# A change to a kernel

A Trainium2 kernel in raw Bass. Each change is traced through the code before it is run; then its result is given, and at the end why.

## The inputs

The reference program's inputs, by name, type and shape:

~~~text
x: float32 [128, 32, 256]
ctx_1024: float32 [128, 257, 256]
mask_1x1xSxS2_bk0: bool [1, 1, 32, 257]
L0_xattn_Wq: float32 [256, 256]
L0_xattn_bq: float32 [256]
L0_xattn_Wk: float32 [256, 256]
L0_xattn_bk: float32 [256]
L0_xattn_Wv: float32 [256, 256]
L0_xattn_bv: float32 [256]
L0_xattn_Wo: float32 [256, 256]
L0_xattn_bo: float32 [256]
L0_attn_W_in: float32 [256, 1024]
L0_attn_b_in: float32 [1024]
L0_attn_conv_w: float32 [512, 1, 4]
L0_attn_conv_b: float32 [512]
L0_attn_A: float32 [512, 16]
L0_attn_C: float32 [512, 16]
L0_attn_Dp: float32 [512]
L0_attn_W_out: float32 [512, 256]
L0_attn_b_out: float32 [256]
L0_ffn_gate_w: float32 [16, 256]
L0_ffn_e_bias: float32 [16]
L0_ffn_gate_proj: float32 [16, 128, 256]
L0_ffn_up_proj: float32 [16, 128, 256]
L0_ffn_down_proj: float32 [16, 256, 128]
L0_ffn_shared_gate_w: float32 [128, 256]
L0_ffn_shared_up_w: float32 [128, 256]
L0_ffn_shared_down_w: float32 [256, 128]
~~~

## The kernel

This version passes the check below. Parts that the changes do not touch are left out, as marked.

~~~python
import concourse.bass as bass
from concourse import mybir
from concourse.alu_op_type import AluOpType as ALU
from contextlib import ExitStack
F32 = mybir.dt.float32
F32R = mybir.dt.float32r
ACT = mybir.ActivationFunctionType
AX = mybir.AxisListType.X
P = 128
BATCH, SEQ, DM = 128, 32, 256
KEYS = 257
HEADS, DK = 16, 16
TOK = BATCH * SEQ
NT = TOK // P
CH = DM // P
BLK = 512
NB = TOK // BLK
TPB = BLK // P
BPB = BLK // SEQ
# ... lines 20 to 29 left out
PAIRS = BATCH // 2
PK = 2 * KEYS
WIN = 258
K_UNITS = tuple((lo, cols, o) for lo, cols in ((0, WIN), (WIN, PK - WIN)) for o in range(CH))
def wait(eng, sem, count):
    if isinstance(count, int) and count <= 0:
        return
    eng.wait_ge(sem, count)
# ... lines 38 to 52 left out
def split_matmul(nc, out, lhs, rhs, start, stop, **kw):
    nc.tensor.matmul(out, lhs[0], rhs[0], start=start, stop=False, **kw)
    nc.tensor.matmul(out, lhs[1], rhs[0], start=False, stop=False, **kw)
    return nc.tensor.matmul(out, lhs[0], rhs[1], start=False, stop=stop, **kw)
class Mem:
    def __init__(self, nc, ctx, tag):
        self.nc, self.ctx, self.tag = nc, ctx, tag
    def sb(self, name, shape, dt=F32):
        return self.ctx.enter_context(self.nc.sbuf_tensor(f"{self.tag}_{name}", shape, dt))
    def ps(self, name, shape=(P, 512)):
        return self.ctx.enter_context(self.nc.psum_tensor(f"{self.tag}_{name}", list(shape), F32))
    def sem(self, name):
        return self.ctx.enter_context(self.nc.semaphore(f"{self.tag}_{name}"))
def inverse_deviation(nc, m, c):
    ve, sd = m.sb("ve", [P, NT]), m.sb("sd", [P, NT])
    var_ready, sqrt_ready, rstd_ready = m.sem("var_ready"), m.sem("sqrt_ready"), m.sem("rstd_ready")
    def on_dve(dve):
        nc.vector.tensor_scalar(ve[:, :], c["mv"][:, :, 1], EPS, None, ALU.add).then_inc(var_ready, 1)
        dve.wait_ge(sqrt_ready, 1)
        nc.vector.reciprocal(c["rstd"][:, :], sd[:, :]).then_inc(rstd_ready, 1)
# ... lines 73 to 77 left out
class NormStage:
# ... lines 79 to 82 left out
    def normalise(self, dve, n):
        c = self.c
        wait(dve, self.tp_ready, n)
        for t in range(TPB):
            ti = n * TPB + t
            last = self.nc.vector.tensor_scalar(
                self.xn[:, t * DM:(t + 1) * DM], c["x_tok"][:, bass.ds(ti, 1), :].rearrange("p a d -> p (a d)"),
                c["mv"][:, bass.ds(ti, 1), 0], c["rstd"][:, bass.ds(ti, 1)], ALU.subtract, ALU.mult)
        last.then_inc(self.xn_ready, 1)
    def transposes(self, pe, n):
# ... lines 93 to 95 left out
        for ci in range(CH):
            for t in range(TPB):
                last = self.nc.tensor.transpose(self.tp[ci][:, t * P:(t + 1) * P],
                                                self.xn[:, t * DM + ci * P:t * DM + (ci + 1) * P],
# ... lines 100 to 106 left out
    def low(self, dve, n):
        for ci in range(CH):
            cols = bass.ds(n * BLK, BLK)
            dve.wait_ge(self.hi_ready, n * CH + ci + 1)
            self.nc.vector.tensor_tensor(self.xTl[:, ci, cols], self.tp[ci][:, :],
                                         self.xTh[:, ci, cols].bitcast(F32), ALU.subtract
# ... lines 113 to 115 left out
def set_up(nc, a, c):
    with ExitStack() as ctx:
        m = Mem(nc, ctx, "set")
        w_raw = m.sb("w_raw", [P, 3, CH, DM])
        mask_i = m.sb("mask_i", [P, KEYS], mybir.dt.int32)
        mask_f = m.sb("mask_f", [P, KEYS])
        keep = m.sb("keep", [P, 3])
        fours = m.sb("fours", [64, 16])
        stats = m.sb("stats", [P, NT, 6])
# ... lines 125 to 127 left out
        XT = NT // 4
# ... lines 129 to 137 left out
        def _(act):
# ... lines 139 to 142 left out
            act.dma_start(c["b_qk"][:, :, :], a["b_qk"]).then_inc(b_in, 16)
# ... lines 144 to 150 left out
        def _(pool):
# ... lines 152 to 161 left out
            for k, (tile, rows, n) in enumerate(((c["quarter"], SEQ, 4), (fours, 4, 16))):
# ... lines 163 to 173 left out
        def _(dve):
# ... lines 175 to 179 left out
            def mask():
                dve.wait_ge(mask_in, 16)
                ch.link(nc.vector.tensor_copy(mask_f[:, :], mask_i[:, :]))
                ch.link(nc.vector.tensor_scalar(c["mask_add"][:, :], mask_f[:, :], -NEG, NEG, ALU.mult, ALU.add))
                ch.link(nc.vector.reduce_sum(keep[:, 0:1], mask_f[:, :], AX))
                ch.link(nc.vector.reciprocal(keep[:, 1:2], keep[:, 0:1]))
                ch.link(nc.vector.tensor_scalar(keep[:, 2:3], keep[:, 1:2], 0.0, None, ALU.mult))
                ch.link(nc.vector.tensor_scalar(c["mask_add"][:, :], c["mask_add"][:, :], keep[:, 2:3], None, ALU.add))
                dve.wait_ge(made, 11)
                ch.link(nc.vector.tensor_reduce(c["query_of"][:, :],
                                                c["ident"][:, :].rearrange("p (k q) -> p q k", q=SEQ), AX, ALU.add))
# ... lines 191 to 202 left out
            dve.wait_ge(aggr, NT)
def queries(nc, a, c, xTh, xTl):
    with ExitStack() as ctx:
        m = Mem(nc, ctx, "q")
        qp = [m.ps(f"qp{i}") for i in range(2)]
        vp = m.ps("vp")
        rstd_dve, rstd_act = inverse_deviation(nc, m, c)
        norm = NormStage(nc, m, c, m.sb("xn", [P, TPB * DM]), [m.ps(f"tp{i}") for i in range(CH)], xTh, xTl)
        last_raw = m.sb("last_raw", [P, CH, BATCH])
        last_hi, last_lo = m.sb("last_hi", [P, CH, BATCH], F32R), m.sb("last_lo", [P, CH, BATCH], F32R)
        v_blk = m.sb("v_blk", [P, CH, PAIRS, 2, 2, 4])
        vw_sb = [m.sb(f"vw_sb{i}", [P, 2, DM]) for i in range(2)]
        wp = [m.ps(f"wp{i}") for i in range(2)]
        b_wide = m.sb("b_wide", [P, CH, P])
        S = {k: m.sem(k) for k in ("last_in", "ctx_in", "v_blk_ready", "last_hi_ready", "last_lo_ready", "v_ready",
                                   "wp_ready", "vw_ready", "vw_out0", "vw_out1", "b_wide_ready", "b_o_ready")}
# ... lines 219 to 221 left out
        def _(pe):
            norm.transposes(pe, 0)
            pe.wait_ge(S["last_lo_ready"], 1)
            for o in range(CH):
                for ci in range(CH):
                    split_matmul(nc, vp[:, o * P:(o + 1) * P], (c["wh"][:, 2, ci, o * P:(o + 1) * P],
# ... lines 228 to 230 left out
            for ci in range(CH):
                last = nc.tensor.matmul(vp[:, DM:], b_wide[:, ci, :], c["w_o"][:, ci, :], start=ci == 0,
                                        stop=ci == CH - 1)
            last.then_inc(S["v_ready"], 1)
            def block_of_queries(n):
                norm.ready(pe, n)
                cols = bass.ds(n * BLK, BLK)
                for o in range(CH):
                    wait(pe, biased_q, (n - 1) * CH + o + 1)
                    for ci in range(CH):
                        last = split_matmul(nc, qp[o][:, :], (c["wh"][:, 0, ci, o * P:(o + 1) * P],
                                                              c["wl"][:, 0, ci, o * P:(o + 1) * P]),
                                            (xTh[:, ci, cols], xTl[:, ci, cols]), ci == 0, ci == CH - 1)
                    last.then_inc(q_ready, 1)
            def values_out(i):
                pe.wait_ge(S["v_blk_ready"], CH * 2)
                wait(pe, S["vw_ready"], i - 1)
                for t in (2 * i, 2 * i + 1):
                    for o in range(CH):
                        last = nc.tensor.matmul(wp[i % 2][64 * o:64 * o + 64, (t % 2) * DM:(t % 2 + 1) * DM],
# ... lines 251 to 262 left out
        def _(act):
            def block_of_queries(n):
                for o in range(CH):
                    act.wait_ge(q_ready, n * CH + o + 1)
                    nc.scalar.activation(c["q"][:, o, bass.ds(n * BLK, BLK)], qp[o][:, :], ACT.Identity,
                                         bias=c["b_qk"][:, 0, o:o + 1]).then_inc(biased_q, 1)
# ... lines 269 to 284 left out
        def _(sp):
# ... lines 286 to 289 left out
            for i in range(NB):
                sp.wait_ge(S["vw_ready"], i + 1)
                for o in range(CH):
                    for h in range(2):
                        sp.dma_start(a["vw"].rearrange("(t h) (o r) n -> h o r t n", h=2, o=CH)[h, o, :, 2 * i:2 * i + 2, :],
# ... lines 295 to 298 left out
        def _(dve):
            rstd_dve(dve)
            norm.normalise(dve, 0)
            nc.vector.tensor_copy(b_wide[:, :, :], c["b_v"][:, :].unsqueeze(2).to_broadcast([P, CH, P])
# ... lines 303 to 311 left out
            for o in range(CH):
                for e in range(2):
                    heads = c["head_rows"][:, :].rearrange("p (i e) -> p e i", e=2)[:, e, :]
                    nc.vector.tensor_tensor(
                        v_blk[:, o, :, e, :, :],
                        vp[:, o * P:(o + 1) * P].rearrange("p (x b) -> p x b", b=2).unsqueeze(3).to_broadcast([P, PAIRS, 2, 4]),
                        heads.unsqueeze(1).unsqueeze(1).to_broadcast([P, PAIRS, 2, 4]), ALU.mult
                        ).then_inc(S["v_blk_ready"], 1)
            nc.vector.tensor_tensor(c["b_o"][:, :], vp[:, DM:], c["b_o"][:, :], ALU.add).then_inc(S["b_o_ready"], 1)
# ... lines 321 to 328 left out
        def _(pool):
            pool.wait_ge(S["b_o_ready"], 1)
            with pool.Fori(0, NB) as n:
                pool.wait_ge(norm.xn_ready, n + 1)
                xb = c["x_tok"][:, bass.ds(n * TPB, TPB), :]
                nc.gpsimd.tensor_tensor(xb, xb, c["b_o"][:, :].unsqueeze(1).to_broadcast([P, TPB, DM]), ALU.add
                                        ).then_inc(biased, 1)
            pool.wait_ge(biased, NB)
def attention(nc, a, c):
    with ExitStack() as ctx:
        m = Mem(nc, ctx, "at")
        ctx_raw = c["ctx_raw"]
        ctx_hi = [m.sb(f"ctx_hi{i}", [P, CH, PK], F32R) for i in range(2)]
# ... lines 342 to 349 stand in the diff
        inv = [m.sb(f"inv{i}", [P, 4]) for i in range(2)]
        q_now = [m.sb(f"q_now{i}", [P, CH, 2, SEQ]) for i in range(2)]
        pT = [m.sb(f"pT{i}", [P, 2, 512]) for i in range(2)]
        p_last = m.sb("p_last", [P, 4, 8])
        o_even = [m.sb(f"o_even{i}", [P, CH, SEQ]) for i in range(2)]
        oT = m.sb("oT", [P, CH, P])
# ... lines 356 to 365 stand in the diff
            "norm_ready", "t_ready", "t_last_ready", "pT0_ready", "pT1_ready",
            "av_ready", "oT_ready", "y_ready", "x_ready", "dve_chain")}
        block = ctx.enter_context(nc.Block())
        turn = [None]
        def arrived(eng, n, par):
            wait(eng, S[f"ctx_in{par}"], (n // 2 if isinstance(n, int) else turn[0] + 2 - par) * 16)
# ... lines 372 to 375 left out
        def load_vw(sp, t):
            wait(sp, S["y_ready"], t)
            for half in range(2):
                for o in range(CH):
                    sp.dma_start(vw[half * 32 + o * 16:half * 32 + o * 16 + 16, :],
                                 a["vw"][bass.ds(t, 1), o * 32 + half * 16:o * 32 + half * 16 + 16, :].rearrange(
                                     "a p n -> (a p) n")).then_inc(S["vw_in"], 16)
        @block.sync
        def _(sp):
            with sp.Fori(0, PAIRS // 2 - 1) as j:
                load(sp, sp.snap(j * 2 + 2), 0)
                load(sp, sp.snap(j * 2 + 3), 1)
                load_vw(sp, j)
            load_vw(sp, NT - 1)
        def pe_k(pe, n, par):
            pe.wait_ge(S["ctx_hi_ready"], n + 1)
# ... lines 392 to 425 stand in the diff
                pe.wait_ge(S["k123_ready"], n * 3 + 3)
                wait(pe, S["pT0_ready"], n * 2)
                wait(pe, S["pT1_ready"], n * 2)
            else:
                pe.wait_ge(S["masked"], n * 8 + 4)
            pe.wait_ge(S["q_ready"], n * 2 + b + 1)
            for o in range(CH):
                for i in range(4):
                    rows = slice(32 * i, 32 * i + 32)
                    q = q_now[b][rows, o, :, :].rearrange("p e q -> p (e q)")
                    last = nc.tensor.matmul(sc[i][64 * o:64 * o + 64, 0:KEYS], q,
                                            k[rows, o, b * KEYS:(b + 1) * KEYS], start=True, stop=True,
                                            tile_position=(32 * i, 64 * o))
# ... lines 439 to 445 stand in the diff
                    last = nc.tensor.transpose(sc[2 * b + kt][:, i * P:(i + 1) * P], prob[:, b, i, kt * P:(kt + 1) * P],
                                               c["ident"][:, :])
# ... lines 448 to 493 stand in the diff
        def _(pe):
            pe_k(pe, 0, 0)
            pe_step(pe, 0, 0)
            pe_step(pe, 1, 1)
            with pe.Fori(0, PAIRS // 2 - 2) as j:
                turn[0] = j
                pe_step(pe, j * 2 + 2, 0)
# ... lines 501 to 516 stand in the diff
            wait(act, S["vp_ready"], n * 2 - 2)
            nc.scalar.activation(ctx_hi[par][:, :, :], ctx_raw[par][:, :, :], ACT.Copy
                                 ).then_inc(S["ctx_hi_ready"], 1)
        def act_exp(act, n, b, groups):
# ... lines 521 to 527 stand in the diff
            act.wait_ge(S["t_ready"], n * 4 + b * 2 + 1)
            wait(act, S["av_ready"], n * 2 + b - 1)
            nc.scalar.activation(pT[b][:, 0, :], sc[2 * b][:, :], ACT.Copy).then_inc(S["pT0_ready"], 1)
        def act_step(act, n, par, k_next=True):
            if k_next:
                act_ctx(act, n + 1, 1 - par)
# ... lines 534 to 540 left out
        def _(act):
# ... lines 542 to 545 left out
            with act.Fori(0, PAIRS // 2 - 2) as j:
                turn[0] = j
                act_step(act, j * 2 + 2, 0)
                act_step(act, j * 2 + 3, 1)
            act_step(act, PAIRS - 2, 0)
            act_step(act, PAIRS - 1, 1, False)
        def pool_ctx(pool, n, par):
            pool.wait_ge(S["ctx_hi_ready"], n + 1)
# ... lines 554 to 563 stand in the diff
            nc.gpsimd.tensor_tensor(q_now[b][:, :, :, :], q.unsqueeze(2).to_broadcast([P, CH, 2, SEQ]),
                                    c["odd_even"][:, :].unsqueeze(1).unsqueeze(3).to_broadcast([P, CH, 2, SEQ]),
                                    ALU.mult).then_inc(S["q_ready"], 1)
        def pool_step(pool, n, par, more=True):
            if more:
                pool_ctx(pool, n + 1, 1 - par)
            pool_norm(pool, n, 0)
            if more:
                for b in range(2):
                    pool_q(pool, n + 1, b)
            pool_norm(pool, n, 1)
        @block.gpsimd
# ... lines 576 to 581 stand in the diff
            pool_step(pool, 1, 1)
            with pool.Fori(0, PAIRS // 2 - 2) as j:
                pool_step(pool, j * 2 + 2, 0)
                pool_step(pool, j * 2 + 3, 1)
            pool_step(pool, PAIRS - 2, 0)
            pool_step(pool, PAIRS - 1, 1, False)
        def dve_k(dve, n):
# ... lines 589 to 603 stand in the diff
                    wait(dve, S["exp_ready"], n * 8 + b * 4 - 4)
                dve.wait_ge(S["s_ready"], n * 8 + i + 1)
                settle(nc, spot[0:1, i:i + 1])
                nc.vector.tensor_tensor_reduce(
# ... lines 608 to 623 stand in the diff
                                    c["quarter"][:, :].unsqueeze(2).to_broadcast([P, 4, 8]), ALU.mult
                                    ).then_inc(S["p_last_ready"], 1)
# ... lines 626 to 632 stand in the diff
                                    last_ps[rows, :].unsqueeze(1).to_broadcast([32, 2, SEQ]),
# ... lines 634 to 641 stand in the diff
            q0 = (par * 2 + b) * SEQ
            nc.vector.scalar_tensor_tensor(out=oT[:, :, q0:q0 + SEQ], in0=o[:, :, 1, :], scalar=c["odd_even"][:, 1:2],
                                           in1=o_even[b][:, :, :], op0=ALU.mult, op1=ALU.add
                                           ).then_inc(S["oT_ready"], 1)
        def dve_x(dve, t):
            dve.wait_ge(S["y_ready"], t + 1)
            xt = c["x_tok"][:, bass.ds(t, 1), :].rearrange("p a d -> p (a d)")
            nc.vector.tensor_tensor(xt, yb, xt, ALU.add).then_inc(S["x_ready"], 1)
        def dve_stats(dve, ch, t, part):
            if part == 0:
                dve.wait_ge(S["x_ready"], t + 1)
# ... lines 653 to 655 left out
            elif part == 1:
# ... lines 657 to 659 left out
            else:
                ch.sync()
                ch.add(nc.vector.tensor_reduce(c["mv"][:, bass.ds(t, 1), :].rearrange("p a d -> p (a d)"),
                                               mv_tile[:, :].unsqueeze(2), AX, ALU.add))
        def dve_step(dve, ch, n, par, k_next=True):
            first = isinstance(n, int) and n == 0
# ... lines 666 to 682 stand in the diff
            if tile is not None:
                dve_x(dve, tile)
            dve_p_last(dve, n)
            dve_pT(dve, n, 0)
            dve_pT(dve, n, 1)
        @block.vector
        def _(dve):
# ... lines 690 to 693 left out
            first = ch.n
            with dve.Fori(0, PAIRS // 2 - 2) as j:
                per = 4 + 3
                ch.at(j * per + first)
                turn[0] = j
# ... lines 699 to 701 left out
            ch.at(first + per * (PAIRS // 2 - 2))
            dve_step(dve, ch, PAIRS - 2, 0)
            dve_step(dve, ch, PAIRS - 1, 1, False)
            for b in range(2):
                dve_o(dve, ch, PAIRS - 1, 1, b)
            dve_p_blk(dve, PAIRS - 1, 1)
            dve_x(dve, NT - 1)
            for part in range(3):
                dve_stats(dve, ch, NT - 1, part)
# ... lines 711 to 715 left out
WG, WD = 2 * CH * P, DM
def recurrent(nc, a, c, xTh, xTl):
    with ExitStack() as ctx:
        m = Mem(nc, ctx, "rec")
        xpad = [m.sb(f"xpad{i}", [P, BPB, SEQ + TAPS - 1]) for i in range(2)]
# ... lines 721 to 728 left out
        proj = [m.ps(f"proj{i}") for i in range(2)]
        up = m.ps("up", (NS, 512))
        yp = [m.ps(f"yp{i}") for i in range(2)]
        op = [m.ps(f"op{i}") for i in range(2)]
        S = {k: m.sem(k) for k in ("proj_ready", "x_part", "conv_start", "padded", "conv_step", "conv_ready",
                                   "up_ready", "u_ready", "sum_ready", "h_ready", "h_block_ready", "gate_ready",
                                   "sig_ready", "yp_ready",
                                   "dir_ready", "gated", "y_ready", "op_ready", "x_ready", "biased", "stat_step")}
# ... lines 737 to 744 left out
        def _(sp):
            for i in range(CH):
                sp.dma_start(w_raw[:, i, :], a["W_in"][i * P:(i + 1) * P, :]).then_inc(w_in[i], 16)
            for name, src in (("A", a["A"].rearrange("(c p) n -> p c n", p=P)), ("C_T", a["C_T"]),
                              ("w_out", a["W_out"].rearrange("(c p) n -> p c n", p=P)), ("cols", a["cols"]),
# ... lines 750 to 753 left out
        def _(pe):
            def product(bank, e, cols):
                for ci in range(CH):
                    last = split_matmul(nc, bank[:, :], (c["wih"][:, ci, e * P:(e + 1) * P],
                                                         c["wil"][:, ci, e * P:(e + 1) * P]),
                                        (xTh[:, ci, cols], xTl[:, ci, cols]), ci == 0, ci == CH - 1)
# ... lines 760 to 776 left out
            def gates(g, js):
                for j in js:
                    if isinstance(g, int) and g == 0 and j < 2:
# ... lines 780 to 789 left out
            def outputs(g, ts):
                pe.wait_ge(S["y_ready"], g * 2 + ts[0] // 2 + 1)
                for t in ts:
                    wait(pe, S["x_ready"], g * TPB + t - 1)
                    for j in range(ECH):
                        last = nc.tensor.matmul(op[t % 2][:, 0:DM], y[:, j, t * P:(t + 1) * P], c["w_out"][:, j, :],
# ... lines 796 to 820 left out
        def _(act):
            cv = c["cols"]
            def inputs(g, before=None, steps=None, more=True):
                cols = bass.ds(g * BLK, BLK)
                for j in range(ECH):
                    act.wait_ge(S["proj_ready"], g * ECH + j + 1)
                    wait(act, S["conv_ready"], g * ECH + j - 1)
                    nc.scalar.activation(xpad[j % 2][:, :, TAPS - 1:TAPS - 1 + SEQ],
                                         proj[j % 2][:, :].rearrange("p (b s) -> p b s", s=SEQ), ACT.Identity,
# ... lines 830 to 833 left out
                    nc.scalar.activation(conv[:, j, cols].rearrange("p (b s) -> p b s", s=SEQ), xpad[j % 2][:, :, 0:SEQ],
                                         ACT.Identity, bias=cv[:, 8 + j:9 + j],
# ... lines 836 to 847 left out
            def block_of_states(g, half):
                wait(act, S["yp_ready"], g * ECH)
                act.wait_ge(S["h_ready"], (half + 1) * SEQ)
                nc.scalar.activation(h_block[:, :], state[rows[half], bass.ds((g - half * HB) * BLK, BLK)], ACT.Copy
                                     ).then_inc(S["h_block_ready"], 1)
            def recur(half, base, i):
                s = base + i
                if isinstance(s, int) and s < 0:
                    return
                hs = state[rows[half], :].rearrange("n (b s) -> n b s", s=SEQ)
                if isinstance(s, int) and s == 0:
                    act.wait_ge(S["u_ready"], (half + 1) * HB)
                    nc.scalar.activation(hs[:, :, 0], hs[:, :, 0], ACT.Tanh).then_inc(S["h_ready"], 1)
                else:
                    act.wait_ge(S["sum_ready"], half * (SEQ - 1) + s)
# ... lines 863 to 892 left out
            for i in range(5):
                recur(0, SEQ - 5, i)
# ... lines 895 to 913 left out
        def _(pool):
            pool.memset(xpad[0][:, :, 0:TAPS - 1], 0.0).then_inc(S["padded"], 1)
            pool.memset(xpad[1][:, :, 0:TAPS - 1], 0.0).then_inc(S["padded"], 1)
            for half in range(HALF):
                hs = state[rows[half], :].rearrange("n (b s) -> n b s", s=SEQ)
                with pool.Fori(1, SEQ) as s:
                    pool.wait_ge(S["h_ready"], s + half * SEQ)
# ... lines 921 to 925 left out
        def _(dve):
            dve.wait_ge(S["padded"], 2)
            cv = c["cols"]
            def convolution(g, turned=True, normalised=True):
                for j in range(ECH):
# ... lines 931 to 935 left out
                    acc = conv[:, j, bass.ds(g * BLK, BLK)].rearrange("p (b s) -> p b s", s=SEQ)
                    for i in range(1, TAPS):
                        if i > 1:
                            dve.wait_ge(S["conv_step"], (g * ECH + j) * (TAPS - 2) + i - 1)
                        ins = nc.vector.scalar_tensor_tensor(
                            out=acc, in0=xpad[j % 2][:, :, i:i + SEQ],
                            scalar=cv[:, 12 + j * TAPS + i:13 + j * TAPS + i], in1=acc, op0=ALU.mult, op1=ALU.add)
                        ins.then_inc(S["conv_ready"] if i == TAPS - 1 else S["conv_step"], 1)
            def gated(g, js):
                for j in js:
                    part = conv[:, j, bass.ds(g * BLK, BLK)]
                    dve.wait_ge(S["yp_ready"], g * ECH + j + 1)
                    nc.vector.scalar_tensor_tensor(
                        out=part, in0=part, scalar=cv[:, 28 + j:29 + j],
                        in1=yp[j % 2][:, :], op0=ALU.mult, op1=ALU.add).then_inc(S["dir_ready"], 1)
                    dve.wait_ge(S["sig_ready"], g * ECH + j + 1)
                    dve.wait_ge(S["dir_ready"], g * ECH + j + 1)
                    nc.vector.tensor_tensor(part, proj[j % 2][:, :], part, ALU.mult).then_inc(S["gated"], 1)
            def outputs(g, ts):
                for t in ts:
# ... lines 956 to 960 left out
                    nc.vector.tensor_tensor(xt, op[t % 2][:, 0:DM], xt, ALU.add).then_inc(S["x_ready"], 1)
                    dve.wait_ge(S["x_ready"], ti + 1)
# ... lines 963 to 989 left out
            dve.wait_ge(S["stat_step"], NT * 3)
def routing(nc, a, c, xTh, xTl):
    with ExitStack() as ctx:
# ... lines 993 to 997 left out
        score, choice = m.sb("score", [P, NT, NE]), m.sb("choice", [P, NT, NE])
        beats = [m.sb(f"beats{i}", [P, NT, NE]) for i in range(3)]
        rank, grank = m.sb("rank", [P, NT, NE]), m.sb("grank", [P, NT, NG])
        wins, gwins = m.sb("wins", [P, NT, NE]), m.sb("gwins", [P, NT, NG])
        pair = [m.sb(f"pair{i}", [P, NT, NG]) for i in range(8)]
        norm = [m.sb(f"norm{i}", [P, NT]) for i in range(2)]
        weight = c["weight"][:, :, :]
        rstd_dve, rstd_act = inverse_deviation(nc, m, c)
        norm_block = NormStage(nc, m, c, m.sb("xn", [P, TPB * DM]), [m.ps(f"tp{i}") for i in range(CH)], xTh, xTl)
        lg = [m.ps(f"lg{i}") for i in range(2)]
        tk = m.ps("tk")
# ... lines 1009 to 1013 left out
        y_sb = m.sb("y_sb", [P, TPB * DM])
        gp, up, yp = [lg[0], m.ps("gp1")], [lg[1], m.ps("up1")], norm_block.tp
        S = {k: m.sem(k) for k in ("gw_in", "bias_in", "zeroed", "gw_ready", "lg_ready", "logT_ready", "tk_ready",
                                   "score_ready", "chain", "w_in", "w_ready", "g_ready", "u_ready", "act_ready", "up_ready",
                                   "h_ready", "h_hi_ready", "h_lo_ready", "y_ready", "y_read", "x_ready", "next_in")}
# ... lines 1019 to 1029 left out
        def add(pool, b):
            pool.wait_ge(S["y_read"], b + 1)
            xb = c["x_tok"][:, b * TPB:(b + 1) * TPB, :].rearrange("p t d -> p (t d)")
            pool.tensor_tensor(xb, xb, y_sb[:, :], ALU.add).then_inc(S["x_ready"], 1)
        @block.gpsimd
        def _(pool):
# ... lines 1036 to 1043 left out
            for b in range(NB):
# ... lines 1045 to 1047 left out
                pool.tensor_tensor(h[:, :], act_g[b % 2][:, :], up_sb[b % 2][:, :], ALU.mult).then_inc(S["h_ready"], 1)
# ... lines 1049 to 1054 left out
            pool.wait_ge(S["x_ready"], LATE)
        @block.tensor
        def _(pe):
            norm_block.transposes(pe, 0)
            pe.wait_ge(S["gw_ready"], 2)
            for n in range(NB):
# ... lines 1061 to 1064 left out
                for ci in range(CH):
                    cols = slice(n * BLK, (n + 1) * BLK)
                    last = split_matmul(nc, lg[n % 2][:, :], (gwh[:, ci, :], gwl[:, ci, :]),
                                        (xTh[:, ci, cols], xTl[:, ci, cols]), ci == 0, ci == CH - 1)
                last.then_inc(S["lg_ready"], 1)
            pe.wait_ge(S["logT_ready"], NB)
            for t in range(NT):
# ... lines 1072 to 1074 left out
            def down(b):
# ... lines 1076 to 1079 left out
                for t in range(TPB):
                    hs = slice(t * P, (t + 1) * P)
                    last = split_matmul(nc, yp[t // 2][:, t % 2 * DM:(t % 2 + 1) * DM], (h_hi[:, hs], h_lo[:, hs]),
# ... lines 1083 to 1085 left out
            def gate_and_up(b):
                cols = slice(b * BLK, (b + 1) * BLK)
                for kind, bank, done, read in ((0, gp, "g_ready", "act_ready"), (1, up, "u_ready", "up_ready")):
                    wait(pe, S[read], b - 1)
                    for ci in range(CH):
                        w0 = (kind * CH + ci) * P
                        last = split_matmul(nc, bank[b % 2][:, :], (w_hi[:, w0:w0 + P], w_lo[:, w0:w0 + P]),
                                            (xTh[:, ci, cols], xTl[:, ci, cols]), ci == 0, ci == CH - 1)
# ... lines 1094 to 1101 left out
        def _(act):
# ... lines 1103 to 1113 left out
            def read_out(b):
                act.wait_ge(S["y_ready"], b + 1)
                wait(act, S["x_ready"], b)
# ... lines 1117 to 1135 left out
        def _(dve):
# ... lines 1137 to 1158 left out
            ch.link(tt(choice[:, :, :], score[:, :, :], e_bias[:, :].unsqueeze(1).to_broadcast([P, NT, NE]), ALU.add))
# ... lines 1160 to 1190 left out
            ch.link(tt(choice[:, :, :].rearrange("p t (g i) -> p (t g) i", i=PG),
                       choice[:, :, :].rearrange("p t (g i) -> p (t g) i", i=PG),
                       pair[1][:, :, :].rearrange("p t g -> p (t g)").unsqueeze(2).to_broadcast([P, NT * NG, PG]),
                       ALU.mult))
            ranks(choice, rank, wins, NE)
            ch.link(nc.vector.tensor_scalar(beats[0][:, :, :], rank[:, :, :], 4.0, None, ALU.is_lt))
            ch.link(tt(weight, score[:, :, :], beats[0][:, :, :], ALU.mult))
            ch.link(nc.vector.reduce_sum(norm[0][:, :], weight, AX))
            ch.link(nc.vector.tensor_scalar(norm[0][:, :], norm[0][:, :], 1e-20, None, ALU.add))
            ch.link(nc.vector.reciprocal(norm[1][:, :], norm[0][:, :]))
            ch.link(tt(weight, weight, norm[1][:, :].unsqueeze(2).to_broadcast([P, NT, NE]), ALU.mult))
            ch.link(nc.vector.tensor_scalar(weight, weight, 2.5, None, ALU.mult))
# ... lines 1203 to 1209 left out
def experts(nc, a, c, xTh, xTl, out):
    with ExitStack() as ctx:
# ... lines 1212 to 1219 left out
        gp = [m.ps(f"gp{i}") for i in range(2)]
        up = [m.ps(f"up{i}") for i in range(2)]
        yp = m.ps("yp", (P, TPB, DM))
        S = {k: m.sem(k) for k in ("w_in0", "w_in1", "w_hi_ready", "w_lo_ready", "g_ready", "u_ready",
                                   "act_ready", "h_ready", "h_hi_ready", "h_lo_ready",
                                   "y_ready", "x_ready", "stored")}
        block = ctx.enter_context(nc.Block())
        def over_experts(eng, first, other, end):
            def expert(e, par):
                first(e, par)
# ... lines 1230 to 1242 left out
        def _(sp):
            def load(e, par):
                if not isinstance(e, int):
# ... lines 1246 to 1252 left out
            for b in range(NB):
                sp.wait_ge(S["x_ready"], of(NE - 1, b) + 1)
# ... lines 1255 to 1258 left out
        def _(pe):
            def up_products(e, b, par, bpar):
# ... lines 1261 to 1263 left out
                cols = bass.ds(b * BLK, BLK)
                for kind, bank, done in ((0, gp[bpar], "g_ready"), (1, up[bpar], "u_ready")):
                    for ci in range(CH):
                        w0 = (kind * CH + ci) * P
                        last = split_matmul(nc, bank[:, :], (w_hi[par][:, w0:w0 + P], w_lo[par][:, w0:w0 + P]),
                                            (xTh[:, ci, cols], xTl[:, ci, cols]), ci == 0, ci == CH - 1)
                    last.then_inc(S[done], 1)
            def down_product(i, par, bpar):
                pe.wait_ge(S["h_hi_ready"], i + 1)
                pe.wait_ge(S["h_lo_ready"], i + 1)
                wait(pe, S["x_ready"], i)
                for t in range(TPB):
                    hs = slice(t * P, (t + 1) * P)
                    last = split_matmul(nc, yp[:, t, :], (h_hi[bpar][:, hs], h_lo[bpar][:, hs]),
                                        (w_hi[par][:, WG:WG + WD], w_lo[par][:, WG:WG + WD]), True, True)
                last.then_inc(S["y_ready"], 1)
            def first(e, par):
                pe.wait_ge(S["w_lo_ready"], e + 1)
                up_products(e, 0, par, 0)
                if not (isinstance(e, int) and e == 0):
# ... lines 1284 to 1287 left out
            over_experts(pe, first, other, lambda: down_product(NE * NB - 1, 1, 1))
        @block.scalar
        def _(act):
# ... lines 1291 to 1301 left out
            def pair_of(e):
                return e // 2 if isinstance(e, int) else half[0]
# ... lines 1304 to 1330 left out
        def _(dve):
# ... lines 1332 to 1336 left out
            def hidden(i, bpar):
# ... lines 1338 to 1340 left out
                nc.vector.tensor_tensor(h[bpar][:, :], act_g[:, :], up[bpar][:, :], ALU.mult).then_inc(S["h_ready"], 1)
            def add(e, i, b):
                dve.wait_ge(S["y_ready"], i + 1)
                for t in range(TPB):
                    ti = b * TPB + t
                    xt = c["x_tok"][:, bass.ds(ti, 1), :].rearrange("p a d -> p (a d)")
                    last = nc.vector.scalar_tensor_tensor(
                        out=xt, in0=yp[:, t, :],
                        scalar=c["weight"][:, bass.ds(ti, 1), bass.ds(e, 1)].rearrange("p a b -> p (a b)"), in1=xt,
                        op0=ALU.mult, op1=ALU.add)
                last.then_inc(S["x_ready"], 1)
# ... lines 1352 to 1410 left out
def kernel(**inputs):
# ... lines 1412 to 1448 left out
    a["vw"] = nc.dram_tensor("vw", (NT, 64, DM), F32, kind="Internal").ap()
# ... lines 1450 to 1453 left out
~~~

## The check

Each version is built for the chip and then run in the instruction-level simulator with its race detector on. The run must end, and the outputs must be finite and agree with the reference within bounds. A version can fail by a data race, a semaphore race, a deadlock, NaN or inf, wrong values, a read of memory that it has not written, or a refusal by the build. The simulator fills memory that was never written with NaN and refuses most reads of bytes that still belong to an earlier tile. The race detector takes semaphore waits and drains, with what follows from them, as order. Queue order serves between TensorE's matmuls and transposes, except in the row-tile case below; on another engine it does not order a compute instruction's write after an earlier compute instruction's read, whatever the distance. It also counts as data races, when nothing orders them, two engines on one PSUM bank and 32-partition quadrant, reads included; two matmuls from different row tiles of one tiling mode into one bank and quadrant; and two Pool instructions in which different Q7 cores both read or both write the same 16 partitions, the cores being counted from each operand's start partition. A wait on an engine's compute instruction covers its earlier compute instructions. Most reads of SBUF or PSUM bytes last written under another tensor's name are refused, padding included.

## Change 1, to the kernel above

~~~diff
--- before.py
+++ after.py
@@ -342,8 +342,8 @@
         ctx_lo = [m.sb(f"ctx_lo{i}", [P, CH, PK], F32R) for i in range(2)]
         k = m.sb("k", [P, CH, PK])
         v_sb = [m.sb(f"v_sb{i}", [P, 2, 2, DM]) for i in range(2)]
-        vw = m.sb("vw", [64, DM])
-        p_blk = m.sb("p_blk", [64, P])
+        vw = m.sb("vw", [P, DM])
+        p_blk = m.sb("p_blk", [P, P])
         prob = m.sb("prob", [P, 2, 4, KEYS])
         least = [m.sb(f"least{i}", [P, 4]) for i in range(2)]
         total = [m.sb(f"total{i}", [P, 4]) for i in range(2)]
@@ -356,10 +356,11 @@
         spot = m.sb("spot", [1, 10])
         stats, mv_tile = m.sb("stats", [P, 6]), m.sb("mv_tile", [P, 2])
         sc = [m.ps(f"sc{i}") for i in range(4)]
-        pj = [m.ps(f"pj{i}") for i in range(2)]
-        ob = [m.ps(f"ob{i}") for i in range(2)]
-        yb = pj[0][:, 0:DM]
-        last_ps = pj[1][0:64, 0:SEQ]
+        pj = [m.ps(f"pj{i}") for i in range(3)]
+        k_bank = (2, 0, 1, 2)
+        ob = m.ps("ob")
+        yb = ob[:, DM:2 * DM]
+        last_ps = ob[0:64, DM:DM + SEQ]
         S = {s: m.sem(s) for s in (
             "ctx_in0", "ctx_in1", "ctx_hi_ready", "ctx_lo_ready", "vw_in", "p_zero", "p_last_ready", "p_blk_ready",
             "q_ready", "kp_ready", "k0_ready", "k123_ready", "vp_ready", "v0_ready", "v1_ready", "s_ready", "masked", "exp_ready", "inv_ready",
@@ -392,34 +393,30 @@
             pe.wait_ge(S["ctx_lo_ready"], n + 1)
             for u, (lo, cols, o) in enumerate(K_UNITS):
                 if u == 0:
+                    wait(pe, S["k123_ready"], n * 3)
+                elif u == 1:
                     wait(pe, S["v0_ready"], n)
-                elif u == 1:
+                elif u == 2:
                     wait(pe, S["v1_ready"], n)
-                elif u == 2:
+                else:
                     pe.wait_ge(S["k0_ready"], n + 1)
-                else:
-                    pe.wait_ge(S["k123_ready"], n * 3 + 1)
                 for ci in range(CH):
-                    last = split_matmul(nc, pj[u % 2][:, 0:cols],
+                    last = split_matmul(nc, pj[k_bank[u]][:, 0:cols],
                                         (c["wh"][:, 1, ci, o * P:(o + 1) * P], c["wl"][:, 1, ci, o * P:(o + 1) * P]),
                                         (ctx_hi[par][:, ci, lo:lo + cols], ctx_lo[par][:, ci, lo:lo + cols]),
                                         ci == 0, ci == CH - 1)
                 last.then_inc(S["kp_ready"], 1)
-        def pe_v(pe, n, par, b):
-            if b == 0:
-                pe.wait_ge(S["k123_ready"], n * 3 + 2)
-                x_done = (n - 1) // 2 if isinstance(n, int) else turn[0] + par
-                wait(pe, S["x_ready"], x_done)
-            else:
-                pe.wait_ge(S["k123_ready"], n * 3 + 3)
-                wait(pe, S["p_blk_ready"], n)
-            for kt in range(2):
+        def pe_v(pe, n, par, b, kts):
+            if kts[0] == 0:
+                pe.wait_ge(S["k123_ready"], n * 3 + 1 + b)
+            for kt in kts:
                 lo = b * KEYS + kt * P
                 for ci in range(CH):
                     last = split_matmul(nc, pj[b][:, kt * DM:(kt + 1) * DM],
                                         (ctx_hi[par][:, ci, lo:lo + P], ctx_lo[par][:, ci, lo:lo + P]),
                                         (c["wh"][:, 2, ci, :], c["wl"][:, 2, ci, :]), ci == 0, ci == CH - 1)
-            last.then_inc(S["vp_ready"], 1)
+            if kts[-1] == 1:
+                last.then_inc(S["vp_ready"], 1)
         def pe_scores(pe, n, b):
             if b == 0:
                 pe.wait_ge(S["k0_ready"], n + 1)
@@ -439,7 +436,7 @@
                     if o == CH - 1:
                         last.then_inc(S["s_ready"], 1)
         def pe_transposes(pe, n, b):
-            pe.wait_ge(S["norm_ready"], n * 2 + b + 1)
+            pe.wait_ge(S["norm_ready"], n * 4 + b * 2 + 2)
             pe.wait_ge(S["masked"], n * 8 + 6 + 2 * b)
             for kt in range(2):
                 for i in range(4):
@@ -448,46 +445,50 @@
                 last.then_inc(S["t_ready"], 1)
         def pe_last(pe, n, par):
             pe.wait_ge(S["p_last_ready"], n + 1)
+            wait(pe, S["oT_ready"], n * 2)
+            wait(pe, S["p_blk_ready"], n)
+            wait(pe, S["x_ready"], n // 2 if isinstance(n, int) else turn[0] + par_next[0])
             nc.tensor.matmul(last_ps[32 * par:32 * par + 32, :], p_last[:, :, :].rearrange("p a b -> p (a b)"),
                              c["query_of"][:, :], start=True, stop=True, tile_position=(0, 32 * par)
                              ).then_inc(S["t_last_ready"], 1)
+        par_next = [0]
         def pe_av(pe, n, par, b):
             pe.wait_ge(S["pT0_ready"], n * 2 + b + 1)
             pe.wait_ge(S["pT1_ready"], n * 2 + b + 1)
             pe.wait_ge(S[f"v{b}_ready"], n + 1)
-            wait(pe, S["oT_ready"], n * 2 + b - 1)
             for g in range(CH):
                 for kt in range(2):
                     for j in range(4):
                         hd = slice(g * P + 32 * j, g * P + 32 * j + 32)
                         q0 = j * P + g * 64
-                        last = nc.tensor.matmul(ob[b][32 * j:32 * j + 32, g * 64:(g + 1) * 64], v_sb[par][:, b, kt, hd],
+                        last = nc.tensor.matmul(ob[32 * j:32 * j + 32, b * P + g * 64:b * P + (g + 1) * 64], v_sb[par][:, b, kt, hd],
                                                 pT[b][:, kt, q0:q0 + 64], start=kt == 0, stop=kt == 1,
                                                 tile_position=(0, 32 * j))
             last.then_inc(S["av_ready"], 1)
-        def pe_out(pe, t, last_k):
+        def pe_out(pe, t):
             pe.wait_ge(S["oT_ready"], t * 4 + 4)
-            pe.wait_ge(S["k123_ready"], last_k)
+            pe.wait_ge(S["p_blk_ready"], t * 2 + 2)
             for ci in range(CH):
                 nc.tensor.matmul(yb, oT[:, ci, :], c["w_o"][:, ci, :], start=ci == 0, stop=False)
             pe.wait_ge(S["vw_in"], t * 64 + 64)
-            pe.wait_ge(S["p_blk_ready"], t * 2 + 2)
             last = nc.tensor.matmul(yb, p_blk[:, :], vw[:, :], start=False, stop=True)
             last.then_inc(S["y_ready"], 1)
         def pe_step(pe, n, par):
             first, final = isinstance(n, int) and n == 0, isinstance(n, int) and n == PAIRS - 1
-            pe_v(pe, n, par, 0)
+            par_next[0] = par
+            pe_v(pe, n, par, 0, (0, 1))
             pe_scores(pe, n, 0)
             if not first:
+                pe_last(pe, n - 1, 1 - par)
                 for b in range(2):
                     pe_av(pe, n - 1, 1 - par, b)
-                pe_last(pe, n - 1, 1 - par)
+            pe_v(pe, n, par, 1, (0,))
             pe_scores(pe, n, 1)
-            pe_v(pe, n, par, 1)
+            pe_v(pe, n, par, 1, (1,))
             if not final:
                 pe_k(pe, n + 1, 1 - par)
             if not first and par == 0:
-                pe_out(pe, n // 2 - 1 if isinstance(n, int) else turn[0], n * 3 + 5)
+                pe_out(pe, n // 2 - 1 if isinstance(n, int) else turn[0])
             pe_transposes(pe, n, 0)
             pe_transposes(pe, n, 1)
         @block.tensor
@@ -501,16 +502,16 @@
                 pe_step(pe, j * 2 + 3, 1)
             pe_step(pe, PAIRS - 2, 0)
             pe_step(pe, PAIRS - 1, 1)
+            pe_last(pe, PAIRS - 1, 1)
             for b in range(2):
                 pe_av(pe, PAIRS - 1, 1, b)
-            pe_last(pe, PAIRS - 1, 1)
-            pe_out(pe, NT - 1, PAIRS * 3)
+            pe_out(pe, NT - 1)
         def act_k(act, n, us):
             for u in us:
                 lo, cols, o = K_UNITS[u]
                 act.wait_ge(S["kp_ready"], n * 4 + u + 1)
                 wait(act, S["s_ready"], n * 8)
-                nc.scalar.activation(k[:, o, lo:lo + cols], pj[u % 2][:, 0:cols], ACT.Identity,
+                nc.scalar.activation(k[:, o, lo:lo + cols], pj[k_bank[u]][:, 0:cols], ACT.Identity,
                                      bias=c["b_qk"][:, 1, o:o + 1]).then_inc(S["k123_ready"], 1)
         def act_ctx(act, n, par):
             arrived(act, n, par)
@@ -521,7 +522,7 @@
             for g in groups:
                 act.wait_ge(S["masked"], n * 8 + b * 4 + g + 1)
                 if g == 0:
-                    wait(act, S["inv_ready"], n * 2 + b - 1)
+                    wait(act, S["inv_ready"], n * 4 + b * 2 - 2)
                 nc.scalar.activation(prob[:, b, g, :], prob[:, b, g, :], ACT.Exp, bias=least[b][:, g:g + 1],
                                      scale=-1.0, accum_out=total[b][:, g:g + 1]).then_inc(S["exp_ready"], 1)
         def act_pT(act, n, b):
@@ -554,10 +555,11 @@
             nc.gpsimd.tensor_tensor(ctx_lo[par][:, :, :], ctx_raw[par][:, :, :], ctx_hi[par][:, :, :].bitcast(F32),
                                     ALU.subtract).then_inc(S["ctx_lo_ready"], 1)
         def pool_norm(pool, n, b):
-            pool.wait_ge(S["inv_ready"], n * 2 + b + 1)
-            nc.gpsimd.tensor_tensor(prob[:, b, :, :], prob[:, b, :, :],
-                                    inv[b][:, :].unsqueeze(2).to_broadcast([P, 4, KEYS]), ALU.mult
-                                    ).then_inc(S["norm_ready"], 1)
+            for h in range(2):
+                pool.wait_ge(S["inv_ready"], n * 4 + b * 2 + h + 1)
+                nc.gpsimd.tensor_tensor(prob[:, b, 2 * h:2 * h + 2, :], prob[:, b, 2 * h:2 * h + 2, :],
+                                        inv[b][:, 2 * h:2 * h + 2].unsqueeze(2).to_broadcast([P, 2, KEYS]), ALU.mult
+                                        ).then_inc(S["norm_ready"], 1)
         def pool_q(pool, n, b):
             wait(pool, S["s_ready"], n * 8 - 4 + b * 4)
             q = c["q"][:, :, bass.ds((n * 2 + b) * SEQ, SEQ)]
@@ -576,6 +578,9 @@
         def _(pool):
             pool_ctx(pool, 0, 0)
             pool.memset(p_blk[:, :], 0.0).then_inc(S["p_zero"], 1)
+            pool.wait_ge(S["p_zero"], 1)
+            pool.memset(vw[64:, :], 0.0).then_inc(S["p_zero"], 1)
+            pool.wait_ge(S["p_zero"], 2)
             for b in range(2):
                 pool_q(pool, 0, b)
             pool_step(pool, 0, 0)
@@ -589,15 +594,15 @@
             lo, cols, o = K_UNITS[0]
             dve.wait_ge(S["kp_ready"], n * 4 + 1)
             wait(dve, S["s_ready"], n * 8)
-            nc.vector.tensor_scalar(k[:, o, lo:lo + cols], pj[0][:, 0:cols], c["b_qk"][:, 1, o:o + 1], None, ALU.add
+            nc.vector.tensor_scalar(k[:, o, lo:lo + cols], pj[k_bank[0]][:, 0:cols], c["b_qk"][:, 1, o:o + 1], None, ALU.add
                                     ).then_inc(S["k0_ready"], 1)
         def dve_v(dve, n, par, b):
             dve.wait_ge(S["vp_ready"], n * 2 + b + 1)
             wait(dve, S["av_ready"], n * 2 - 3 + b)
             nc.vector.tensor_copy(v_sb[par][:, b, :, :], pj[b][:, :].rearrange("p (k n) -> p k n", k=2)
                                   ).then_inc(S[f"v{b}_ready"], 1)
-        def dve_mask_max(dve, n, b):
-            for g in range(4):
+        def dve_mask_max(dve, n, b, groups):
+            for g in groups:
                 i = b * 4 + g
                 if g == 0:
                     wait(dve, S["t_ready"], n * 4 - 2 + 2 * b)
@@ -608,16 +613,16 @@
                     out=prob[:, b, g, :], in0=sc[g][:, 0:KEYS], in1=c["mask_add"][:, :],
                     scale=-SCALE, scalar=-NEG, op0=ALU.add, op1=ALU.min, accum_out=least[b][:, g:g + 1]
                 ).then_inc(S["masked"], 1)
-        def dve_inv(dve, n, b):
-            dve.wait_ge(S["exp_ready"], n * 8 + b * 4 + 4)
-            wait(dve, S["norm_ready"], n * 2 + b - 1)
-            nc.vector.reciprocal(inv[b][:, :], total[b][:, :]).then_inc(S["inv_ready"], 1)
+        def dve_inv(dve, n, b, h):
+            dve.wait_ge(S["exp_ready"], n * 8 + b * 4 + 2 * h + 2)
+            wait(dve, S["norm_ready"], n * 4 + b * 2 + h - 3)
+            nc.vector.reciprocal(inv[b][:, 2 * h:2 * h + 2], total[b][:, 2 * h:2 * h + 2]).then_inc(S["inv_ready"], 1)
         def dve_pT(dve, n, b):
             dve.wait_ge(S["t_ready"], n * 4 + b * 2 + 2)
             wait(dve, S["av_ready"], n * 2 + b - 1)
             nc.vector.tensor_copy(pT[b][:, 1, :], sc[2 * b + 1][:, :]).then_inc(S["pT1_ready"], 1)
         def dve_p_last(dve, n):
-            dve.wait_ge(S["norm_ready"], n * 2 + 2)
+            dve.wait_ge(S["norm_ready"], n * 4 + 4)
             wait(dve, S["t_last_ready"], n)
             nc.vector.tensor_tensor(p_last[:, :, :],
                                     prob[:, :, :, KEYS - 1].rearrange("p b g -> p (b g)").unsqueeze(1).to_broadcast([P, 4, 8]),
@@ -626,7 +631,7 @@
         def dve_p_blk(dve, n, par):
             dve.wait_ge(S["t_last_ready"], n + 1)
             if par == 0:
-                dve.wait_ge(S["p_zero"], 1)
+                dve.wait_ge(S["p_zero"], 2)
                 wait(dve, S["y_ready"], n // 2 if isinstance(n, int) else turn[0] + 1)
             rows = slice(32 * par, 32 * par + 32)
             nc.vector.tensor_tensor(p_blk[rows, 64 * par:64 * par + 64].rearrange("p (b q) -> p b q", b=2),
@@ -634,8 +639,8 @@
                                     c["batch_rows"][rows, :].unsqueeze(2).to_broadcast([32, 2, SEQ]), ALU.mult
                                     ).then_inc(S["p_blk_ready"], 1)
         def dve_o(dve, ch, n, par, b):
-            dve.wait_ge(S["av_ready"], n * 2 + b + 1)
-            o = ob[b][:, 0:P].rearrange("p (g e q) -> p g e q", g=CH, e=2)
+            dve.wait_ge(S["av_ready"], n * 2 + 2)
+            o = ob[:, b * P:(b + 1) * P].rearrange("p (g e q) -> p g e q", g=CH, e=2)
             ch.link(nc.vector.tensor_scalar(o_even[b][:, :, :], o[:, :, 0, :], c["odd_even"][:, 0:1], None, ALU.mult))
             if b == 0 and par == 0:
                 wait(dve, S["y_ready"], n // 2 if isinstance(n, int) else turn[0] + 1)
@@ -666,17 +671,21 @@
             tile = None if first or par == 1 else n // 2 - 1 if isinstance(n, int) else turn[0]
             before = None if isinstance(n, int) and n < 3 or par == 0 else (n - 3) // 2 if isinstance(n, int) else turn[0]
             dve_v(dve, n, par, 0)
-            dve_mask_max(dve, n, 0)
+            dve_mask_max(dve, n, 0, (0, 1, 2, 3))
+            dve_inv(dve, n, 0, 0)
             if not first:
-                for b in range(2):
-                    dve_o(dve, ch, n - 1, 1 - par, b)
-                dve_p_blk(dve, n - 1, 1 - par)
-            dve_inv(dve, n, 0)
-            dve_mask_max(dve, n, 1)
+                dve_o(dve, ch, n - 1, 1 - par, 0)
+            dve_inv(dve, n, 0, 1)
+            dve_mask_max(dve, n, 1, (0, 1, 2))
             dve_v(dve, n, par, 1)
+            dve_mask_max(dve, n, 1, (3,))
+            dve_inv(dve, n, 1, 0)
             if k_next:
                 dve_k(dve, n + 1)
-            dve_inv(dve, n, 1)
+            dve_inv(dve, n, 1, 1)
+            if not first:
+                dve_o(dve, ch, n - 1, 1 - par, 1)
+                dve_p_blk(dve, n - 1, 1 - par)
             if before is not None:
                 for part in range(3):
                     dve_stats(dve, ch, before, part)
~~~

### Trace

1. Hunks in order.
 - `vw`, `p_blk` grow from 64 to 128 partitions.
 - `pj` becomes three banks with `k_bank = (2, 0, 1, 2)`. `ob` becomes one bank; `yb` is its columns 256:512, `last_ps` its columns 256:288 on partitions 0:64.
 - `pe_k` gets new waits per unit. `pe_v` takes `kts` and drops its `x_ready` and `p_blk_ready` waits.
 - `pe_transposes` waits `norm_ready` at four per pair. `pe_last` gains three waits. `pe_av` loses `oT_ready` and writes `ob` at `b * P`. `pe_out` loses its `k123_ready` wait.
 - PE order: `pe_last` before `pe_av`, and `pe_v(…,1)` split around `pe_scores(n, 1)`.
 - `act_k` reads `pj[k_bank[u]]`; `act_exp`'s `inv_ready` count is rescaled.
 - `pool_norm` and `dve_inv` run in halves. Pool zeroes `vw[64:, :]`; `p_zero` reaches 2.
 - `dve_mask_max` takes `groups`; `dve_o` waits for both `av` halves; `dve_step` is reordered.

2. Space. PSUM: four `sc`, three `pj`, one `ob` make 8 banks of 2 KiB, exactly what exists. In SBUF a 64-row tensor already costs its bytes on all partitions, so the two widenings add nothing per partition. The space closes.

3. Can K-product banks collide with V products? In `pe_k(n+1)` u=1 writes bank 0 after `v0_ready` n+1, the copy of `pj[0]` by `dve_v(n, par, 0)`. u=2 writes bank 1 after `v1_ready` n+1. u=0 writes bank 2 after `k123_ready` 3(n+1), so ACT's unit 3 of pair n has been read. u=3 writes bank 2 after `k0_ready` n+2, the DVE's read of unit 0. In return `pe_v` b=0 waits `k123_ready` 3n+1 (unit 1, bank 0) and b=1 waits 3n+2 (unit 2, bank 1). That uses ACT's unit order 1, 2, 3; the calls are among lines left out, but the counts in the old code used the same order. `act_k` reads the bank through the same `k_bank`.

4. Does splitting V spoil accumulation in `pj[1]`? kt=0 ends with its last `ci` before kt=1 starts with `first_mm`. That clears bits, not data, and nothing further accumulates into kt=0. The scores between them write only `sc`. `vp_ready` rises once, at kt=1.

5. The shared bank `ob`. DVE reads it in `dve_o` (columns 0:256), `dve_p_blk` (`last_ps`) and `dve_x` (`yb`). PE writes it in `pe_last`, `pe_av`, `pe_out`. The Trainium skill's PSUM page says that two engines on the same bank and quadrant collide even at different columns, so every pair needs order.

6. PE step n calls `pe_last(n-1)`. With m = n-1 the waits are `oT_ready` 2m, `p_blk_ready` m, `x_ready` m//2.
 - m=0: all are zero and skipped; nothing precedes.
 - m=1 (step 2, j=0): oT 2, p_blk 1, x = turn 0 + par 0 = 0. No `pe_out` has run.
 - m=2 (step 3, j=0): oT 4, p_blk 2, x = 0+1 = 1. `pe_out(0)` ran in step 2; `dve_x(0)` is awaited.
 - m=61 (step 62): x 30; tiles 0 to 29 were written in steps 2 to 60.
 - m=63 (tail): oT 126, p_blk 63, x 31; tile 30 was written in step 62.
 So every earlier DVE read of the bank is finished. `pe_av` follows on TensorE and inherits this, which is why its own wait can go.

7. Can DVE read `last_ps` while `pe_av` still writes? `t_last_ready` alone would permit it. But `dve_p_blk(n-1)` stands after `dve_o(…, 1)` in the DVE stream, and `dve_o` waits `av_ready` at `n * 2 + 2`, both halves. `dve_o` b=0 has the same wait, so it does not read while b=1 is written. The tail has the same order.

8. `pe_out(t)` at step 2t+2: `oT_ready` 4t+4 covers pairs through 2t+1; `p_blk_ready` 2t+2 covers the last `last_ps` read. Both waits now precede the first `yb` matmul, so nothing on DVE is still in the bank. `dve_x(t)` waits `y_ready` t+1, and the next PE write to `ob` is `pe_last(2t+2)`, which waits `x_ready` t+1.

9. Row tiles and accumulation in `ob`. `p_last` is [128, 32], `v_sb` and `oT` have 128 rows, and `p_blk` and `vw` now also have 128, so all matmuls into this bank use the full row height; queue order serves. `pe_av`'s pair kt=0, kt=1 for a given g and j has no other start in that quadrant between. `yb`'s chain has only waits inside. `yb`'s start overwrites `last_ps` columns already read.

10. Are the added rows of the contraction defined? `p_blk` is zeroed whole; `vw[64:, :]` is zeroed and the loads fill rows 0:64. Does PE see the memset? `p_blk_ready` comes from DVE, whose par 0 `dve_p_blk` waits `p_zero` 2; the par 1 one follows it on DVE. PE waits `p_blk_ready` 2t+2, so the order is transitive.

11. Q7 cores: a memset starting at partition 64 counts its cores from there, so different cores write the same partitions as neighbouring Pool instructions. `p_zero` 1 is awaited before and 2 after, which separates it from both neighbours.

12. Half normalisation counts. `inv_ready` runs in order (0,0), (0,1), (1,0), (1,1), four per pair; Pool waits 4n+2b+h+1. `act_exp` before reusing `total[b]` needs 4(n-1)+2b+2 = 4n+2b-2, as written. `dve_inv` before rewriting half h of `inv[b]` needs 4(n-1)+2b+h+1 = 4n+2b+h-3, as written. Transposes need 4n+2b+2 and `dve_p_last` 4n+4. The exp wait for half h is 8n+4b+2h+2. While DVE reads `total[b][:, 0:2]`, ACT may write columns 2:4, disjoint bytes.

13. Mask order: `masked` still rises b=0 g 0..3, then b=1 g 0,1,2,3 with `dve_v` between. `pe_scores(n, 1)` needs 8n+4, transposes 8n+6 and 8n+8. The `g == 0` guards run only in the first call for each b, covering later groups.

14. Deadlock? DVE step n: `dve_o(n-1, 0)` needs `pe_av(n-1)`, whose waits are on DVE steps up to n-1 and pT copies of n-1. `dve_v(n, 1)` needs PE's kt=1, after `pe_scores(n, 1)`, which needs only `masked` 8n+4. PE's u=2 needs that `dve_v`; u=3 needs `dve_k`. `dve_k` now follows `dve_inv(n, 1, 0)`, needing `exp_ready` 8n+6. `pe_out` needs `dve_p_blk(n-1)`, after `dve_inv(n, 1, 1)` and `dve_k`, all fed by PE work issued before `pe_out`. `dve_x` comes after `dve_p_blk`. No cycle shows.

15. One place cannot be seen: `act_step`'s order of `act_exp` and `act_k` (lines 534 to 540 left out). If ACT ran unit 3 before exp group 1 of b=1, a cycle would arise through `dve_k`; units 1 and 2 have no such dependence on b=1 exps. Nothing printed shows that order.

16. `oT` reuse: `dve_o` b=0, par 0 still waits `y_ready` n//2 before writing; b=1 follows. The chain count stays 4+3 per loop trip, since the links were only moved.

17. Weighing: every shared-bank pair has a closing line, the rescaled counts agree, and new zero rows are ordered. The riskiest new access is `dve_p_blk` reading `last_ps` beside `pe_av` in one bank, closed by `dve.wait_ge(S["av_ready"], n * 2 + 2)` ahead of it. The remaining doubt is the unseen ACT order of step 15. The forecast is a pass.

Verdict before the run: it passes the check (chance of passing: 80 in 100).

### Result

The version passed the check. It also gave the right result on a Trainium2 chip.

## Why change 1 passed

A near version failed with a data race:

~~~text
PsumBankConflict: PSUM bank conflict (core 0): DVE READ(at_ob) and the earlier PE WRITE(at_ob) both use PSUM bank 7, partitions 0-31, and nothing orders them: the earlier instruction is PE instruction #360 and engine DVE is only synchronized with PE instructions through #347.
Prior Instruction I-971 :  PE Matmult out=[dt.float32@at_ob_set+192:[[512, 32], [1, 64]]] in=[dt.float32@at_pT1_set+576:[[1024, 128], [1, 64]], dt.float32@at_v_sb0_set+896:[[1024, 128], [1, 32]]] start_tensor_calc=False stop_tensor_calc=True tile_size=(128, 32) tile_position=(0, 0) 
[cut]
~~~

From that version to this one:

~~~diff
--- before.py
+++ after.py
@@ -447,4 +447,5 @@
             pe.wait_ge(S["p_last_ready"], n + 1)
             wait(pe, S["oT_ready"], n * 2)
+            wait(pe, S["p_blk_ready"], n)
             wait(pe, S["x_ready"], n // 2 if isinstance(n, int) else turn[0] + par_next[0])
             nc.tensor.matmul(last_ps[32 * par:32 * par + 32, :], p_last[:, :, :].rearrange("p a b -> p (a b)"),
@@ -467,8 +468,8 @@
         def pe_out(pe, t):
             pe.wait_ge(S["oT_ready"], t * 4 + 4)
+            pe.wait_ge(S["p_blk_ready"], t * 2 + 2)
             for ci in range(CH):
                 nc.tensor.matmul(yb, oT[:, ci, :], c["w_o"][:, ci, :], start=ci == 0, stop=False)
             pe.wait_ge(S["vw_in"], t * 64 + 64)
-            pe.wait_ge(S["p_blk_ready"], t * 2 + 2)
             last = nc.tensor.matmul(yb, p_blk[:, :], vw[:, :], start=False, stop=True)
             last.then_inc(S["y_ready"], 1)
@@ -639,5 +640,5 @@
                                     ).then_inc(S["p_blk_ready"], 1)
         def dve_o(dve, ch, n, par, b):
-            dve.wait_ge(S["av_ready"], n * 2 + b + 1)
+            dve.wait_ge(S["av_ready"], n * 2 + 2)
             o = ob[:, b * P:(b + 1) * P].rearrange("p (g e q) -> p g e q", g=CH, e=2)
             ch.link(nc.vector.tensor_scalar(o_even[b][:, :, :], o[:, :, 0, :], c["odd_even"][:, 0:1], None, ALU.mult))
~~~

`ob`, `yb` and `last_ps` now share one PSUM bank: `ob = m.ps("ob")`, with both `pe_av` halves at `b * P`. The easiest break is `dve_o` for b=0 reading its columns while TensorE still writes the b=1 columns. Disjoint columns do not help: the PSUM page of the Trainium skill says any two engines on one bank and 32-partition quadrant collide, and the checker counts the same.

`dve.wait_ge(S["av_ready"], n * 2 + 2)` keeps it right, since both halves must finish before either is read. In the near version it was `n * 2 + b + 1`, so b=0 waited for the first half only.

The message fits. The write at `at_ob_set+192` is b=1 (128) plus g=1 (64), with `stop_tensor_calc=True` (kt=1) and tile position (0, 0), so j=0. That is the 13th of the half's 16 matmuls, and 347 + 13 = 360: DVE was synchronised through the last matmul of b=0. The DVE instruction is cut from the message, but it is the `dve_o` b=0 read: every other DVE read of `ob` comes after a wait that covers both halves.

Before the change each b had its own bank (`ob[b]`), so the per-half wait sufficed. This version also gave the right result on the chip.

The trace in hindsight. The forecast was right. Step 7 decided it, in "`dve_o` b=0 has the same wait, so it does not read while b=1 is written"; step 5 supplied the rule.

Step 14 is false in "needs only `masked` 8n+4": `pe_scores` with b=1 also waits `q_ready` at 2n+2, from Pool.

Step 17 names `dve_p_blk` as the riskiest access; the near version's message points instead to `dve_o` b=0. `dve_p_blk` came after `dve_o` b=1, which waited 2n+2 even there.

Steps 3 and 15 rested on left-out ACT lines; the pass settles that they cause no race and no deadlock.

To carry over. When buffers that had separate PSUM banks are merged into one, check that each engine's wait before reading covers every other engine's write still in flight to that bank and quadrant, not only the write to the columns it reads.
